# A change to a kernel

A Trainium2 kernel in Tile for eight cores. Each change is traced through the code before it is run; then its result is given, and at the end why.

## The inputs

From the reference program:

~~~python
kernel_name = 'mk_adaln_d1_jaxref_r8_88c12a'
_drawn_inputs = setup_float32
def setup_float32(seed: int=0):
    np.random.seed(seed)
    _w = jnp.asarray
    def _L0_attn_setup():
        import math
        import jax, jax.numpy as jnp
        import numpy as np
        B, T, D = (2, 256, 256)
        NH, NKV = (32, 8)
        HD = D // NH
        key = jax.random.key(0)
        kx, kq, kk, kv, ko = jax.random.split(key, 5)
        s = 1.0 / math.sqrt(D)
        return {'x': jax.random.normal(kx, (B, T, D), dtype=jnp.float32), 'wq': jax.random.normal(kq, (D, NH * HD), dtype=jnp.float32) * s, 'wk': jax.random.normal(kk, (D, NKV * HD), dtype=jnp.float32) * s, 'wv': jax.random.normal(kv, (D, NKV * HD), dtype=jnp.float32) * s, 'wo': jax.random.normal(ko, (NH * HD, D), dtype=jnp.float32) * s}
    _L0_attn_in = _L0_attn_setup()
    def _L0_ffn_setup():
        import jax, jax.numpy as jnp
        import numpy as np
        TOP_K = 4
        key = jax.random.key(0)
        ks = jax.random.split(key, 8)
        B, S, D, E, H, HS = (2, 256, 256, 16, 128, 512)
        scaled = lambda k, shape, fan: jax.random.normal(k, shape, jnp.float32) * fan ** (-0.5)
        return {'x': jax.random.normal(ks[0], (B, S, D), jnp.float32), 'w_router': scaled(ks[1], (D, E), D), 'we1': scaled(ks[2], (E, D, H), D), 'we3': scaled(ks[3], (E, D, H), D), 'we2': scaled(ks[4], (E, H, D), H), 'ws1': scaled(ks[5], (D, HS), D), 'ws3': scaled(ks[6], (D, HS), D), 'ws2': scaled(ks[7], (HS, D), HS)}
    _L0_ffn_in = _L0_ffn_setup()
    _L0_c = _w((lambda *s: np.random.randn(*s).astype(np.float32) * 0.05)(2, 256))
    _L0_wmod = _w((lambda *s: np.random.randn(*s).astype(np.float32) * 0.05)(256, 6 * 256) * 256 ** (-0.5))
    _d = {'L0_attn_x': _L0_attn_in['x'], 'L0_attn_wq': _L0_attn_in['wq'], 'L0_attn_wk': _L0_attn_in['wk'], 'L0_attn_wv': _L0_attn_in['wv'], 'L0_attn_wo': _L0_attn_in['wo'], 'L0_ffn_w_router': _L0_ffn_in['w_router'], 'L0_ffn_we1': _L0_ffn_in['we1'], 'L0_ffn_we3': _L0_ffn_in['we3'], 'L0_ffn_we2': _L0_ffn_in['we2'], 'L0_ffn_ws1': _L0_ffn_in['ws1'], 'L0_ffn_ws3': _L0_ffn_in['ws3'], 'L0_ffn_ws2': _L0_ffn_in['ws2'], 'L0_c': _L0_c, 'L0_wmod': _L0_wmod}
    _x0 = _d['L0_attn_x']
    _d['L0_attn_x'] = jax.random.normal(jax.random.fold_in(jax.random.key(0), 1), (2, 1024, 256), dtype=_x0.dtype)
    del _x0
    return _d
def setup_float32(seed=0):
    import zlib
    import numpy as np
    out = dict(_drawn_inputs(seed))
    spreads = {}
    factors = {}
    for name, (base, spread) in spreads.items():
        noise = np.random.default_rng([zlib.crc32(name.encode()), seed]).standard_normal(out[name].shape)
        drawn = base * np.exp(spread * noise) if base else spread * noise
        out[name] = jnp.asarray(drawn.astype(out[name].dtype))
    for name, factor in factors.items():
        out[name] = (out[name] * factor).astype(out[name].dtype)
    return out
def setup_inputs():
    return {k: jnp.asarray(v).astype(jnp.bfloat16) for k, v in setup_float32(0).items()}
~~~

## The kernel

This version passes the check below.

~~~python
import concourse.bass as bass
from concourse import mybir
from concourse.libnrt import (
    PhysicalAddress,
    get_dma_mask_from_physical,
    logical_to_physical_core_id,
)
BF = mybir.dt.bfloat16
F32 = mybir.dt.float32
ACT = mybir.ActivationFunctionType
ALU = mybir.AluOpType
AX = mybir.AxisListType
ENG = mybir.EngineType
ALL8 = ("core_a", "core_b", "hbm")
QUAD = ("core_b", "hbm")
EPS = 1e-5
def input_shard_spec():
    return {
        "L0_attn_x": ("core_a", None, None),
        "L0_c": ("core_a", None),
        "L0_attn_wq": (None, QUAD),
        "L0_attn_wk": (None, QUAD),
        "L0_attn_wv": (None, QUAD),
    }
def core_plan(arm):
    me = arm.logical
    base = me - me % 8
    phys = [
        logical_to_physical_core_id(base + r, arm.node_id_4, trn_type="TRN2")
        for r in range(8)
    ]
    masks = [get_dma_mask_from_physical(phys[me % 8], p) for p in phys]
    return me % 8, phys, masks
def pick(mask, n, taken=0):
    free = [e for e in range(16) if (mask & ~taken) >> e & 1]
    assert len(free) >= n
    return sum(1 << e for e in free[:n])
CHUNKS = [[(0, 1), (2, 3)], [(4, 5)], [(6, 7)]]
def kernel(tc, ins, outs):
    nc = tc.nc
    x_d = ins["L0_attn_x"]
    out_d = outs[0]
    V, S, G, T, SY = nc.vector, nc.scalar, nc.gpsimd, nc.tensor, nc.sync
    n_of = [sum(32 * len(g) for g in c) for c in CHUNKS]
    where = {}
    for ci, c in enumerate(CHUNKS):
        off = 0
        for g in c:
            for qi in g:
                where[qi] = (ci, g, off)
            off += 32 * len(g)
    pid = SY.partition_id()
    rq = pid % 4
    with (
        tc.sbuf_pool(name="const", bufs=1) as cp,
        tc.sbuf_pool(name="work", bufs=2) as wp,
        tc.psum_pool(name="ps_s", bufs=2) as ps_s,
        tc.psum_pool(name="ps_o", bufs=1) as ps_o,
        tc.psum_pool(name="ps_m", bufs=3) as ps_m,
    ):
        yall = [cp.tile([n, 4, 64], BF, name=f"yall{i}") for i, n in enumerate(n_of)]
        gath = [cp.tile([n, 8, 256], BF, name=f"gath{i}") for i, n in enumerate(n_of)]
        def mt(shape, dt, name):
            return ps_m.tile(shape, dt, name=name, tag="m")
        xsb = cp.tile([128, 8, 256], BF, name="xsb")
        xt = x_d[0].rearrange("(t p) d -> p t d", p=128)
        ccol = cp.tile([128, 2], BF, name="ccol")
        wqr = cp.tile([128, 2, 64], BF, name="wqr")
        wkr = cp.tile([128, 2, 16], BF, name="wkr")
        wv = cp.tile([128, 2, 16], BF, name="wv")
        wmod = cp.tile([128, 2, 1536], BF, name="wmod")
        wmv = ins["L0_wmod"].rearrange("(p k) c -> p k c", k=2)
        warm = cp.tile([1, 2], F32, name="warm")
        SY.dma_start(out=xsb[:, 0:1, :], in_=xt[:, 0:1, :])
        S.dma_start(out=ccol[:], in_=ins["L0_c"].rearrange("o (p k) -> (o p) k", k=2))
        S.dma_start(out=wqr[:], in_=ins["L0_attn_wq"].rearrange("(p k) c -> p k c", k=2))
        SY.dma_start(out=wmod[:, :, 0:512], in_=wmv[:, :, 0:512])
        SY.dma_start(out=wkr[:], in_=ins["L0_attn_wk"].rearrange("(p k) c -> p k c", k=2))
        SY.dma_start(out=xsb[:, 1:2, :], in_=xt[:, 1:2, :])
        SY.dma_start(out=wv[:], in_=ins["L0_attn_wv"].rearrange("(p k) c -> p k c", k=2))
        SY.dma_start(out=xsb[:, 2:4, :], in_=xt[:, 2:4, :])
        SY.dma_start(out=xsb[:, 4:8, :], in_=xt[:, 4:8, :])
        wo = cp.tile([128, 2, 256], BF, name="wo")
        wr = cp.tile([128, 2, 2, 16], BF, name="wr")
        w1 = cp.tile([128, 16, 2, 128], BF, name="w1")
        w3 = cp.tile([128, 16, 2, 128], BF, name="w3")
        w2 = cp.tile([128, 16, 256], BF, name="w2")
        s1 = cp.tile([128, 2, 512], BF, name="s1")
        s3 = cp.tile([128, 2, 512], BF, name="s3")
        s2 = cp.tile([128, 4, 256], BF, name="s2")
        SY.dma_start(out=wmod[:, :, 512:1536], in_=wmv[:, :, 512:1536])
        SY.dma_start(out=wo[:], in_=ins["L0_attn_wo"].rearrange("(p k) c -> p k c", k=2))
        for h in range(2):
            SY.dma_start(out=wr[:, :, h, :], in_=ins["L0_ffn_w_router"].rearrange("(p k) c -> p k c", k=2))
        SY.dma_start(out=s1[:], in_=ins["L0_ffn_ws1"].rearrange("(p k) c -> p k c", k=2))
        SY.dma_start(out=s3[:], in_=ins["L0_ffn_ws3"].rearrange("(p k) c -> p k c", k=2))
        xres = []
        for ci, c in enumerate(CHUNKS):
            t = cp.tile([n_of[ci], 256], BF, name=f"xres{ci}")
            off = 0
            for g in c:
                L = 32 * len(g)
                xv = x_d[0, 128 * g[0] : 128 * g[0] + 4 * L, :].rearrange("(r i) d -> r i d", r=4)
                SY.dma_start(out=t[off : off + L, :], in_=xv[bass.ds(rq, 1), :, :].rearrange("o i d -> (o i) d"))
                off += L
            xres.append(t)
        SY.dma_start(out=w1[:], in_=ins["L0_ffn_we1"].rearrange("e (p k) h -> p e k h", k=2))
        SY.dma_start(out=w3[:], in_=ins["L0_ffn_we3"].rearrange("e (p k) h -> p e k h", k=2))
        SY.dma_start(out=s2[:], in_=ins["L0_ffn_ws2"].rearrange("(e p) d -> p e d", p=128))
        SY.dma_start(out=w2[:], in_=ins["L0_ffn_we2"].rearrange("e p d -> p e d"))
        identf = cp.tile([128, 128], F32, name="identf")
        ident = cp.tile([128, 128], BF, name="ident")
        idle = cp.tile([128, 512], BF, name="idle")
        V.memset(idle[:], 0.0)
        mhalf = cp.tile([128, 2], F32, name="mhalf")
        V.memset(mhalf[:], -0.5)
        wqp = cp.tile([128, 2, 2, 128], BF, name="wqp")
        wkp = cp.tile([128, 2, 128], BF, name="wkp")
        V.memset(wqp[:], 0.0)
        V.memset(wkp[:], 0.0)
        vaug = cp.tile([128, 8, 2, 32], BF, name="vaug")
        V.memset(vaug[:], 0.0)
        V.memset(vaug[:, :, :, 8:9], 1.0)
        G.memset(identf[:], 1.0)
        G.affine_select(out=identf[:], in_=identf[:], pattern=[[-1, 128]], compare_op=ALU.is_equal, fill=0.0, base=0, channel_multiplier=1)
        V.tensor_copy(ident[:], identf[:])
        fold = cp.tile([128, 2, 9], BF, name="fold")
        iw = ident[:].rearrange("p (t g z) -> p t g z", g=2, z=32)
        for t in range(2):
            for sg, z0 in ((1.0, 0), (-1.0, 16)):
                for kk in range(2):
                    qd = wqp[:, kk].rearrange("p j (g t z) -> p t j g z", g=2, t=2)[:, t, :, :, z0 : z0 + 8]
                    qs = wqr[:, kk, :].rearrange("p (g t j d) -> p t j g d", g=2, t=2, j=2)[:, t]
                    V.tensor_scalar_mul(qd, qs, sg)
                kd = wkp[:].rearrange("p k (g t z) -> p t k g z", g=2, t=2)[:, t, :, :, z0 : z0 + 8]
                V.tensor_scalar_mul(kd, wkr[:].rearrange("p k (g d) -> p k g d", g=2), sg)
        msk = cp.tile([128, 2], F32, name="msk")
        iz = identf[:].rearrange("p (g t z) -> p t g z", g=2, t=2)
        for t in range(2):
            V.reduce_sum(msk[:, t : t + 1], iz[:, t], axis=AX.XY)
        th_c = cp.tile([128, 2], F32, name="th_c")
        sc = cp.tile([128, 2], F32, name="sc")
        sch = cp.tile([128, 2], F32, name="sch")
        sc_hi = cp.tile([128, 2], BF, name="sc_hi")
        sc_lo = cp.tile([128, 2], BF, name="sc_lo")
        S.activation(th_c[:], ccol[:], ACT.Tanh, scale=0.5)
        V.scalar_tensor_tensor(sc[:], th_c[:], 1.0, ccol[:], op0=ALU.add, op1=ALU.mult)
        V.tensor_scalar_mul(sch[:], sc[:], 0.5)
        V.tensor_copy(sc_hi[:], sch[:])
        def vecs(secs, name):
            mvp = mt([128, 4], F32, "mvp")
            for m, sec in enumerate(secs):
                wsec = wmod[:, :, 256 * sec : 256 * sec + 256].rearrange("p k (c l) -> p k l c", l=2)
                for l in range(2):
                    for k in range(2):
                        T.matmul(mvp[:, 2 * m + l : 2 * m + l + 1], lhsT=wsec[:, k, l, :], rhs=sc_hi[:, k : k + 1], start=(k == 0), stop=(k == 1))
            mv = cp.tile([128, 4], F32, name=name)
            V.tensor_copy(mv[:, 0:2], mvp[:, 0:2])
            V.tensor_scalar_add(mv[:, 2:4], mvp[:, 2:4], 1.0)
            return mv
        schb = cp.tile([128, 2, 2, 128], BF, name="schb")
        def gate(sec, name):
            gp = mt([128, 256], F32, "gp")
            n = 0
            for part in range(2):
                for k in range(2):
                    T.matmul(gp[:], lhsT=schb[:, part, k, :], rhs=wmod[:, k, 256 * sec : 256 * sec + 256], start=(n == 0), stop=(n == 3))
                    n += 1
            mag = wp.tile([128, 256], F32, name="mag")
            sg = wp.tile([128, 256], F32, name="sg")
            o = cp.tile([128, 256], F32, name=name)
            S.activation(mag[:], gp[:], ACT.Abs, scale=2.0)
            V.tensor_scalar(sg[:], gp[:], 0.0, 0.5, op0=ALU.is_ge, op1=ALU.subtract)
            V.scalar_tensor_tensor(o[:], mag[:], 0.5, sg[:], op0=ALU.max, op1=ALU.mult)
            return o
        qt = cp.tile([128, 2, 1024], BF, name="qt")
        kt = cp.tile([128, 2, 1024], BF, name="kt")
        blocks = [(0,), (1,), (2, 3), (4, 5), (6, 7)]
        stq = cp.tile([128, 5], F32, name="stq")
        stk = cp.tile([128, 5], F32, name="stk")
        def pre(bi):
            tiles = blocks[bi]
            L = len(tiles)
            t0, n = tiles[0], 128 * L
            tok = slice(128 * t0, 128 * t0 + n)
            mvs = wp.tile([128, 2, 2], F32, name="mvs")
            for i, t in enumerate(tiles):
                st = wp.tile([128, 6], F32, name="st")
                V.bn_stats(st[:], xsb[:, t, :])
                V.bn_aggr(mvs[:, i, :], st[:])
            ve = wp.tile([128, 2], F32, name="ve")
            rstd = wp.tile([128, 2], F32, name="rstd")
            V.tensor_scalar_add(ve[:, :L], mvs[:, :L, 1], EPS)
            G.tensor_tensor(rstd[:, :L], ve[:, :L], mhalf[:, :L], op=ALU.pow)
            xn = wp.tile([128, 2, 256], BF, name="xn")
            for i, t in enumerate(tiles):
                V.tensor_scalar(xn[:, i, :], xsb[:, t, :], mvs[:, i, 0:1], rstd[:, i : i + 1], op0=ALU.subtract, op1=ALU.mult)
            yield
            hp = mt([128, 2, 256], BF, "hp")
            for i in range(L):
                xv = xn[:, i, :].rearrange("p (c k) -> p k c", k=2)
                for k in range(2):
                    T.transpose(hp[:, k, 128 * i : 128 * i + 128], xv[:, k, :], ident[:])
            ht = wp.tile([128, 2, 256], BF, name="ht")
            for k in range(2):
                if bi < 2 and k == 0:
                    S.activation(ht[:, k, :n], hp[:, k, :n], ACT.Identity, bias=mva[:, k : k + 1], scale=mva[:, 2 + k : 3 + k])
                else:
                    V.tensor_scalar(ht[:, k, :n], hp[:, k, :n], mva[:, 2 + k : 3 + k], mva[:, k : k + 1], op0=ALU.mult, op1=ALU.add)
            yield
            kp = mt([128, 256], F32, "kp")
            for k in range(2):
                T.matmul(kp[:, :n], lhsT=wkp[:, k, :], rhs=ht[:, k, :n], start=(k == 0), stop=(k == 1))
            S.activation(kt[:, 1, tok], kp[:, :n], ACT.Copy, scale=msk[:, 1:2])
            V.tensor_scalar(kt[:, 0, tok], kp[:, :n], msk[:, 0:1], -1.0e30, op0=ALU.mult, op1=ALU.max, accum_out=stk[:, bi : bi + 1])
            qp = mt([128, 2, 256], F32, "qp")
            for j in range(2):
                for k in range(2):
                    T.matmul(qp[:, j, :n], lhsT=wqp[:, k, j, :], rhs=ht[:, k, :n], start=(k == 0), stop=(k == 1))
            V.tensor_scalar(qt[:, :, tok], qp[:, :, :n], 0.0, -1.0e30, op0=ALU.add, op1=ALU.max, accum_out=stq[:, bi : bi + 1])
            vp = mt([128, 2, 2, 8], F32, "vp")
            for i in range(L):
                for k in range(2):
                    T.matmul(vp[:, i, :, :], lhsT=ht[:, k, 128 * i : 128 * i + 128], rhs=wv[:, k, :], start=(k == 0), stop=(k == 1))
            V.tensor_copy(vaug[:, t0 : t0 + L, :, 0:8], vp[:, :L])
            yield
        scale = 0.5 * 8.0 ** -0.5
        def spin(out):
            T.matmul(out, lhsT=idle[:, :128], rhs=idle[:], start=True, stop=True)
        def scores(qi, c, fill):
            sp = ps_s.tile([128, 2, 512], F32, name="sp")
            if fill:
                spin(sp[:, 0, :])
            for t in range(2):
                for g in range(2):
                    T.matmul(
                        sp[:, g, 256 * t : 256 * t + 256].rearrange("p (j q) -> p j q", j=2), lhsT=kt[64 * g : 64 * g + 64, t, 128 * c : 128 * c + 128],
                        rhs=qt[64 * g : 64 * g + 64, :, 128 * qi : 128 * qi + 128], start=True, stop=True)
            p = wp.tile([128, 2, 512], BF, name="p", bufs=6)
            S.activation(p[:], sp[:], ACT.Exp, scale=scale)
            if c == qi:
                pv = p[:].rearrange("p g (j q) -> p (g j) q", q=128)
                G.affine_select(out=pv, in_=pv, pattern=[[0, 8], [1, 128]], compare_op=ALU.is_ge, fill=0.0, base=0, channel_multiplier=-1)
            return p
        def values(op, qi, c, p):
            for g in range(2):
                o = 32 * (2 * (c % 2) + g)
                T.matmul(
                    op[o : o + 32, :], lhsT=vaug[:, c, g, :], rhs=p[:, g, :],
                    start=(c < 2), stop=(c + 2 > qi), skip_group_check=True)
        ybuf = {}
        def finish_q(op, qi):
            rows = 128 if qi else 64
            osb = wp.tile([128, 512], BF, name="osb")
            V.tensor_copy(osb[:rows, :], op[:rows, :])
            return osb, rows
        def make_y(osb, rows, qi):
            tp = mt([128, 4, 2, 9], F32, "tp")
            for j in range(4):
                T.matmul(tp[:, j, :, :], lhsT=osb[:rows, 128 * j : 128 * j + 128], rhs=fold[:rows, :, :], start=True, stop=True)
            ci, grp, off = where[qi]
            i = grp.index(qi)
            if i == 0:
                ybuf[grp] = wp.tile([128, 2, 64], BF, name="y")
            y = ybuf[grp]
            rec = wp.tile([128, 4, 2, 1], F32, name="rec")
            V.reciprocal(rec[:], tp[:, :, :, 8:9])
            yv = y[:, i, :].rearrange("p (g j d) -> p j g d", g=2, j=4)
            for g in range(2):
                V.tensor_tensor(yv[:, :, g, :], tp[:, :, g, 0:8], rec[:, :, g, :].broadcast_to([128, 4, 8]), op=ALU.mult)
            return i == len(grp) - 1
        def send_y(cc, sem, grp):
            ci, _, off = where[grp[0]]
            y = ybuf[grp]
            L = 32 * len(grp)
            for arm in tc.SwitchCoreId([ENG.Pool], n=256):
                rank, phys, masks = core_plan(arm)
                b4, s = rank - rank % 4, rank % 4
                taken, trs = 0, []
                for r in range(4):
                    m = pick(masks[b4 + r], 4, taken)
                    taken |= m
                    pa = PhysicalAddress.from_phys(phys[b4 + r])
                    lo = L * r % 128
                    trs.append(bass.RemoteDMATransfer(
                        dma_engine_mask=m,
                        srcs=[y[lo : lo + L, L * r // 128, :]],
                        dsts=[bass.Dst(yall[ci][off : off + L, s, :], rid=pa.rid, pnc=pa.pnc, write_sem=sem.sem)],
                    ))
                cc.remote_dma_fused(trs)
        folds = {}
        def ffn(cc, ci):
            n = n_of[ci]
            W = 128 // n
            yield
            yield
            cc.wait_inc(ysem[ci], 16 * len(CHUNKS[ci]), acquire=[yall[ci][:]])
            yield
            ytp = mt([128, 2, n], BF, "ytp")
            yv = yall[ci][:].rearrange("p s e -> p (s e)").rearrange("p (c k) -> p k c", k=2)
            for k in range(2):
                T.transpose(ytp[:, k, :], yv[:, k, :], ident[:n, :n])
            yt = wp.tile([128, 2, n], BF, name="yt")
            V.tensor_copy(yt[:], ytp[:])
            yield
            ap = mt([n, 256], F32, "ap")
            for k in range(2):
                T.matmul(ap[:], lhsT=yt[:, k, :], rhs=wo[:, k, :], start=(k == 0), stop=(k == 1))
            x1 = wp.tile([n, 256], F32, name="x1")
            V.tensor_tensor(x1[:], ap[:], ga[:n, :], op=ALU.mult)
            V.tensor_tensor(x1[:], x1[:], xres[ci][:], op=ALU.add)
            st = wp.tile([n, 6], F32, name="st2")
            mv2 = wp.tile([n, 2], F32, name="mv2")
            V.bn_stats(st[:], x1[:])
            V.bn_aggr(mv2[:], st[:])
            ve = wp.tile([n, 1], F32, name="ve2")
            rstd = wp.tile([n, 1], F32, name="rstd2")
            V.tensor_scalar_add(ve[:], mv2[:, 1:2], EPS)
            G.tensor_tensor(rstd[:], ve[:], mhalf[:n, 0:1], op=ALU.pow)
            yield
            yield
            xn = wp.tile([n, 256], BF, name="xn2")
            V.tensor_scalar(xn[:], x1[:], mv2[:, 0:1], rstd[:], op0=ALU.subtract, op1=ALU.mult)
            yield
            hp = mt([128, 2, n], BF, "hp2")
            xv = xn[:].rearrange("p (c k) -> p k c", k=2)
            for k in range(2):
                T.transpose(hp[:, k, :], xv[:, k, :], ident[:n, :n])
            ht = wp.tile([128, 2, n], BF, name="ht2")
            for k in range(2):
                V.tensor_scalar(ht[:, k, :], hp[:, k, :], mvb[:, 2 + k : 3 + k], mvb[:, k : k + 1], op0=ALU.mult, op1=ALU.add)
            yield "hold"
            lp = mt([128, 16], F32, "lp")
            wrv = wr[:].rearrange("p k h e -> p k (h e)")
            for w in range(W):
                for k in range(2):
                    T.matmul(lp[w * n : w * n + n, :], lhsT=ht[:, k, :], rhs=wrv[:, k, w * 16 // W : w * 16 // W + 16], start=(k == 0), stop=(k == 1), skip_group_check=True)
            cw = wp.tile([128, 16], F32, name="cw")
            def router():
                lg = wp.tile([128, 16], F32, name="lg")
                V.tensor_copy(lg[:], lp[:])
                m8 = wp.tile([128, 8], F32, name="m8")
                V.max(m8[:], lg[:])
                nm = wp.tile([128, 1], F32, name="nm")
                V.tensor_scalar_mul(nm[:], m8[:, 0:1], -1.0)
                ex = wp.tile([128, 16], F32, name="ex")
                S.activation(ex[:], lg[:], ACT.Exp, bias=nm[:])
                em = wp.tile([128, 16], F32, name="em")
                sm = wp.tile([128, 1], F32, name="sm")
                V.scalar_tensor_tensor(em[:], lg[:], m8[:, 3:4], ex[:], op0=ALU.is_ge, op1=ALU.mult, accum_out=sm[:])
                rs = wp.tile([128, 1], F32, name="rs")
                V.reciprocal(rs[:], sm[:])
                V.tensor_scalar(cw[:], em[:], rs[:], 0.4, op0=ALU.mult, op1=ALU.mult)
            ne, ns = 16 // W, 4 // W
            order = list(range(ne, ne + ns)) + list(range(ne))
            groups = [order[i : i + 2] for i in range(0, ne + ns, 2)]
            if W == 4:
                groups = [[ne], [0, 1], [2, 3]]
            gt = wp.tile([128, ne + ns, 128], BF, name="gt")
            last = ci == len(CHUNKS) - 1
            def products(slots):
                ab = mt([128, 2, 256], F32, "ab")
                for x, (we, ws) in enumerate(((w1, s1), (w3, s3))):
                    for k in range(2):
                        for w in range(W):
                            m = len(slots)
                            if slots[0] >= ne:
                                c0 = 128 * (ns * w + slots[0] - ne)
                                rhs = ws[:, k, c0 : c0 + 128 * m]
                                o = ab[w * n : w * n + n, x, : 128 * m]
                            else:
                                e0 = w * ne + slots[0]
                                rhs = we[:, e0 : e0 + m, k, :]
                                o = ab[w * n : w * n + n, x, : 128 * m].rearrange("p (e h) -> p e h", h=128)
                            T.matmul(o, lhsT=ht[:, k, :], rhs=rhs, start=(k == 0), stop=(k == 1), skip_group_check=True)
                return ab
            def gated(slots, ab, gg, at):
                wd = 128 * len(slots)
                th = wp.tile([128, 256], F32, name="th", bufs=3)
                S.activation(th[:, :wd], ab[:, 0, :wd], ACT.Tanh, scale=0.5)
                u = wp.tile([128, 256], F32, name="u", bufs=3)
                V.scalar_tensor_tensor(u[:, :wd], th[:, :wd], 1.0, ab[:, 0, :wd], op0=ALU.add, op1=ALU.mult)
                if slots[0] >= ne:
                    V.scalar_tensor_tensor(gg[:, at : at + wd], u[:, :wd], 0.1, ab[:, 1, :wd], op0=ALU.mult, op1=ALU.mult)
                else:
                    for i, sl in enumerate(slots):
                        c = slice(128 * i, 128 * i + 128)
                        V.scalar_tensor_tensor(gg[:, at + 128 * i : at + 128 * i + 128], u[:, c], cw[:, sl : sl + 1], ab[:, 1, c], op0=ALU.mult, op1=ALU.mult)
            def turn(slots, gg):
                gp = mt([128, 4, 128], BF, "gp2")
                for i in range(len(slots)):
                    T.transpose(gp[:, i, :], gg[:, 128 * i : 128 * i + 128], ident[:])
                i = 0
                while i < len(slots):
                    m = 1
                    while i + m < len(slots) and slots[i + m] == slots[i] + m:
                        m += 1
                    if last:
                        S.copy(gt[:, slots[i] : slots[i] + m, :], gp[:, i : i + m, :])
                    else:
                        V.tensor_copy(gt[:, slots[i] : slots[i] + m, :], gp[:, i : i + m, :])
                    i += m
            prev = None
            done, gg, turns = [], None, []
            for gi in range(len(groups) + 1):
                if gi < len(groups):
                    ab = products(groups[gi])
                    if gi == 0:
                        router()
                if prev:
                    if gg is None:
                        gg = wp.tile([128, 512], BF, name="gg", bufs=3)
                    gated(*prev, gg, 128 * len(done))
                    done += prev[0]
                if turns:
                    yield
                    turn(*turns.pop())
                if len(done) >= 3 or gi == len(groups):
                    turns.append((done, gg))
                    done, gg = [], None
                prev = (groups[gi], ab) if gi < len(groups) else None
                yield
            turn(*turns.pop())
            yield
            acc = mt([128, 256], F32, "moe")
            for i, sl in enumerate(order):
                for w in range(W):
                    rw = w2[:, w * ne + sl, :] if sl < ne else s2[:, w * ns + sl - ne, :]
                    T.matmul(acc[w * n : w * n + n, :], lhsT=gt[:, sl, w * n : w * n + n], rhs=rw, start=(i == 0), stop=(i == ne + ns - 1), skip_group_check=True)
                if i % 4 == 3 and i < ne + ns - 1:
                    yield
            xo = wp.tile([n, 256], BF, name="xo")
            if W == 1:
                t2 = wp.tile([128, 256], F32, name="t2f")
                V.tensor_tensor(t2[:], acc[:], gb[:], op=ALU.mult)
                V.tensor_tensor(xo[:], t2[:], x1[:], op=ALU.add)
            else:
                t2 = wp.tile([128, 256], BF, name="t2")
                V.tensor_tensor(t2[:], acc[:], gb[:], op=ALU.mult)
                if W not in folds:
                    f = cp.tile([128, n], BF, name=f"fold{W}")
                    V.tensor_tensor(f[:], ident[:, 0:n], ident[:, n : 2 * n], op=ALU.add)
                    for w in range(2, W):
                        V.tensor_tensor(f[:], f[:], ident[:, w * n : w * n + n], op=ALU.add)
                    folds[W] = f
                fp = mt([n, 256], F32, "fp")
                T.matmul(fp[:], lhsT=folds[W][:], rhs=t2[:], start=True, stop=True)
                V.tensor_tensor(xo[:], fp[:], x1[:], op=ALU.add)
            send_out(cc, osem[ci], ci, xo)
            store(cc, osem[ci], ci)
        def send_out(cc, sem, ci, xo):
            for arm in tc.SwitchCoreId([ENG.Pool], n=256):
                rank, phys, masks = core_plan(arm)
                pa = PhysicalAddress.from_phys(phys[0])
                cc.remote_dma_fused([bass.RemoteDMATransfer(
                    dma_engine_mask=pick(masks[0], 8),
                    srcs=[xo[:]],
                    dsts=[bass.Dst(gath[ci][:, rank, :], rid=pa.rid, pnc=pa.pnc, write_sem=sem.sem)],
                )])
        def store(cc, sem, ci):
            for arm in tc.SwitchCoreId([ENG.Pool, ENG.SP], n=256):
                rank, phys, masks = core_plan(arm)
                if rank == 0:
                    cc.wait_inc(sem, 64, acquire=[gath[ci][:]])
                    off = 0
                    for g in CHUNKS[ci]:
                        L = 32 * len(g)
                        for b in range(2):
                            ov = out_d[b, 128 * g[0] : 128 * g[0] + 4 * L, :].rearrange("(s i) d -> i s d", s=4)
                            SY.dma_start(out=ov, in_=gath[ci][off : off + L, 4 * b : 4 * b + 4, :])
                        off += L
        with tc.collective(
            replica_groups=[list(range(8))],
            shared_outs=[t[:] for t in yall + gath],
            sems=2 * len(CHUNKS),
        ) as cc:
            ysem, osem = cc.sems[: len(CHUNKS)], cc.sems[len(CHUNKS) :]
            with tc.manual_schedule(engines={ENG.PE, ENG.Activation}):
                pres = [pre(bi) for bi in range(len(blocks))]
                next(pres[0])
                for _ in range(3):
                    dm = mt([128, 512], F32, "dm")
                    for _ in range(4):
                        spin(dm[:])
                mva = vecs((0, 1), "mva")
                next(pres[0])
                next(pres[1])
                next(pres[0])
                V.tensor_tensor(fold[:], iw[:, 0, :, 0:9], iw[:, 1, :, 0:9], op=ALU.add)
                next(pres[1])
                def prep():
                    nonlocal ga, gb, mvb
                    next(pres[1])
                    next(pres[2])
                    yield
                    for bi in range(2, len(blocks)):
                        next(pres[bi])
                        if bi + 1 < len(blocks):
                            next(pres[bi + 1])
                        yield
                        next(pres[bi])
                        if bi == 2:
                            V.tensor_copy(schb[:, 0, :, :], sc_hi[:].unsqueeze(2).broadcast_to([128, 2, 128]))
                            V.tensor_tensor(sc_lo[:], sch[:], sc_hi[:], op=ALU.subtract)
                            V.tensor_copy(schb[:, 1, :, :], sc_lo[:].unsqueeze(2).broadcast_to([128, 2, 128]))
                        yield
                    ga = gate(2, "ga")
                    yield
                    mvb = vecs((3, 4), "mvb")
                    yield
                    gb = gate(5, "gb")
                    prep_busy[0] = False
                ga = gb = mvb = None
                bg = [prep()]
                units = [(qi, c) for qi in range(8) for c in range(qi + 1)]
                ops = {}
                pend, todo = [], []
                def flush():
                    qi = pend[0][0]
                    batch = [w for w in pend if w[0] == qi][:2]
                    if len(batch) < 2 and batch[0][1] != qi:
                        return
                    del pend[: len(batch)]
                    for _, c, p in batch:
                        if c == 0:
                            ops[qi] = ps_o.tile([128, 512], F32, name="op")
                        values(ops[qi], qi, c, p)
                    if c == qi:
                        todo.append((qi, finish_q(ops[qi], qi)))
                def after():
                    while todo:
                        qi, (osb, rows) = todo.pop(0)
                        if make_y(osb, rows, qi):
                            ci, grp, off = where[qi]
                            send_y(cc, ysem[ci], grp)
                            if grp == CHUNKS[ci][-1]:
                                bg.append(ffn(cc, ci))
                held, prep_busy = [], [True]
                def background():
                    for b in bg[:2]:
                        if b is not bg[0] and b in held:
                            continue
                        step = next(b, "end")
                        if step == "end":
                            bg.remove(b)
                        elif step == "hold":
                            held.append(b)
                for qi, c in units:
                    p = scores(qi, c, not (bg and (bg[0] in held or prep_busy[0])))
                    after()
                    if len(pend) >= 2:
                        flush()
                    pend.append((qi, c, p))
                    background()
                while pend:
                    flush()
                    after()
                while bg:
                    background()
~~~

## The check

Each version is built for the chip and then run in the instruction-level simulator with its race detector on. The run must end, and the outputs must be finite and agree with the reference within bounds. A version can fail by a data race, a semaphore race, a deadlock, NaN or inf, wrong values, a read of memory that it has not written, or a refusal by the build. The simulator fills memory that was never written with NaN and refuses most reads of bytes that still belong to an earlier tile. Tile gives a tile its slot at its first write; tiles of one tag take their slots in the order in which the code first writes them, while other ready work may be reordered; a deadlock over slots is found when the kernel is built.

## Change 1, to the kernel above

~~~diff
--- before.py
+++ after.py
@@ -54,6 +54,7 @@
     with (
         tc.sbuf_pool(name="const", bufs=1) as cp,
         tc.sbuf_pool(name="work", bufs=2) as wp,
+        tc.tile_pool(name="dram", bufs=1, space=bass.MemoryType.DRAM) as dp,
         tc.psum_pool(name="ps_s", bufs=2) as ps_s,
         tc.psum_pool(name="ps_o", bufs=1) as ps_o,
         tc.psum_pool(name="ps_m", bufs=3) as ps_m,
@@ -81,7 +82,7 @@
         SY.dma_start(out=xsb[:, 2:4, :], in_=xt[:, 2:4, :])
         SY.dma_start(out=xsb[:, 4:8, :], in_=xt[:, 4:8, :])
         wo = cp.tile([128, 2, 256], BF, name="wo")
-        wr = cp.tile([128, 2, 2, 16], BF, name="wr")
+        wr = cp.tile([128, 2, 16], BF, name="wr")
         w1 = cp.tile([128, 16, 2, 128], BF, name="w1")
         w3 = cp.tile([128, 16, 2, 128], BF, name="w3")
         w2 = cp.tile([128, 16, 256], BF, name="w2")
@@ -90,8 +91,7 @@
         s2 = cp.tile([128, 4, 256], BF, name="s2")
         SY.dma_start(out=wmod[:, :, 512:1536], in_=wmv[:, :, 512:1536])
         SY.dma_start(out=wo[:], in_=ins["L0_attn_wo"].rearrange("(p k) c -> p k c", k=2))
-        for h in range(2):
-            SY.dma_start(out=wr[:, :, h, :], in_=ins["L0_ffn_w_router"].rearrange("(p k) c -> p k c", k=2))
+        SY.dma_start(out=wr[:], in_=ins["L0_ffn_w_router"].rearrange("(p k) c -> p k c", k=2))
         SY.dma_start(out=s1[:], in_=ins["L0_ffn_ws1"].rearrange("(p k) c -> p k c", k=2))
         SY.dma_start(out=s3[:], in_=ins["L0_ffn_ws3"].rearrange("(p k) c -> p k c", k=2))
         xres = []
@@ -288,10 +288,8 @@
                         dsts=[bass.Dst(yall[ci][off : off + L, s, :], rid=pa.rid, pnc=pa.pnc, write_sem=sem.sem)],
                     ))
                 cc.remote_dma_fused(trs)
-        folds = {}
         def ffn(cc, ci):
             n = n_of[ci]
-            W = 128 // n
             yield
             yield
             cc.wait_inc(ysem[ci], 16 * len(CHUNKS[ci]), acquire=[yall[ci][:]])
@@ -330,121 +328,109 @@
             for k in range(2):
                 V.tensor_scalar(ht[:, k, :], hp[:, k, :], mvb[:, 2 + k : 3 + k], mvb[:, k : k + 1], op0=ALU.mult, op1=ALU.add)
             yield "hold"
-            lp = mt([128, 16], F32, "lp")
-            wrv = wr[:].rearrange("p k h e -> p k (h e)")
-            for w in range(W):
-                for k in range(2):
-                    T.matmul(lp[w * n : w * n + n, :], lhsT=ht[:, k, :], rhs=wrv[:, k, w * 16 // W : w * 16 // W + 16], start=(k == 0), stop=(k == 1), skip_group_check=True)
-            cw = wp.tile([128, 16], F32, name="cw")
+            lp = mt([n, 16], F32, "lp")
+            for k in range(2):
+                T.matmul(lp[:], lhsT=ht[:, k, :], rhs=wr[:, k, :], start=(k == 0), stop=(k == 1))
+            last = ci == len(CHUNKS) - 1
+            cbs = wp.tile([128, 16, n], BF, name="cbs")
+            m = 256 // n
+            groups = [list(range(e, e + m)) for e in list(range(16, 20, m)) + list(range(0, 16, m))]
+            gg = wp.tile([128, 20, n], BF, name="gg")
+            cw = wp.tile([n, 16], BF, name="cw")
             def router():
-                lg = wp.tile([128, 16], F32, name="lg")
+                lg = wp.tile([n, 16], F32, name="lg")
                 V.tensor_copy(lg[:], lp[:])
-                m8 = wp.tile([128, 8], F32, name="m8")
+                m8 = wp.tile([n, 8], F32, name="m8")
                 V.max(m8[:], lg[:])
-                nm = wp.tile([128, 1], F32, name="nm")
+                nm = wp.tile([n, 1], F32, name="nm")
                 V.tensor_scalar_mul(nm[:], m8[:, 0:1], -1.0)
-                ex = wp.tile([128, 16], F32, name="ex")
+                ex = wp.tile([n, 16], F32, name="ex")
                 S.activation(ex[:], lg[:], ACT.Exp, bias=nm[:])
-                em = wp.tile([128, 16], F32, name="em")
-                sm = wp.tile([128, 1], F32, name="sm")
+                em = wp.tile([n, 16], F32, name="em")
+                sm = wp.tile([n, 1], F32, name="sm")
                 V.scalar_tensor_tensor(em[:], lg[:], m8[:, 3:4], ex[:], op0=ALU.is_ge, op1=ALU.mult, accum_out=sm[:])
-                rs = wp.tile([128, 1], F32, name="rs")
+                rs = wp.tile([n, 1], F32, name="rs")
                 V.reciprocal(rs[:], sm[:])
                 V.tensor_scalar(cw[:], em[:], rs[:], 0.4, op0=ALU.mult, op1=ALU.mult)
-            ne, ns = 16 // W, 4 // W
-            order = list(range(ne, ne + ns)) + list(range(ne))
-            groups = [order[i : i + 2] for i in range(0, ne + ns, 2)]
-            if W == 4:
-                groups = [[ne], [0, 1], [2, 3]]
-            gt = wp.tile([128, ne + ns, 128], BF, name="gt")
-            last = ci == len(CHUNKS) - 1
-            def products(slots):
+            def spread():
+                if last:
+                    for h in range(2):
+                        cb = mt([128, 8, n], F32, "cb")
+                        for e in range(8):
+                            T.matmul(cb[:, e, :], lhsT=cw[:, 8 * h + e : 8 * h + e + 1].broadcast_to([n, 128]), rhs=ident[:n, :n], start=True, stop=True)
+                        S.copy(cbs[:, 8 * h : 8 * h + 8, :], cb[:])
+                else:
+                    cp_ = mt([16, n], BF, "cwp")
+                    T.transpose(cp_[:], cw[:], ident[:n, :n])
+                    cwt = wp.tile([16, n], BF, name="cwt")
+                    V.tensor_copy(cwt[:], cp_[:])
+                    cd = dp.tile([16, n], BF, name=f"cd{ci}")
+                    SY.dma_start(out=cd[:], in_=cwt[:])
+                    SY.dma_start(out=cbs[:], in_=cd[:].partition_broadcast(128))
+            def products(grp):
                 ab = mt([128, 2, 256], F32, "ab")
                 for x, (we, ws) in enumerate(((w1, s1), (w3, s3))):
-                    for k in range(2):
-                        for w in range(W):
-                            m = len(slots)
-                            if slots[0] >= ne:
-                                c0 = 128 * (ns * w + slots[0] - ne)
-                                rhs = ws[:, k, c0 : c0 + 128 * m]
-                                o = ab[w * n : w * n + n, x, : 128 * m]
-                            else:
-                                e0 = w * ne + slots[0]
-                                rhs = we[:, e0 : e0 + m, k, :]
-                                o = ab[w * n : w * n + n, x, : 128 * m].rearrange("p (e h) -> p e h", h=128)
-                            T.matmul(o, lhsT=ht[:, k, :], rhs=rhs, start=(k == 0), stop=(k == 1), skip_group_check=True)
+                    for i, e in enumerate(grp):
+                        for k in range(2):
+                            lw = we[:, e, k, :] if e < 16 else ws[:, k, 128 * (e - 16) : 128 * (e - 16) + 128]
+                            T.matmul(ab[:, x, i * n : i * n + n], lhsT=lw, rhs=ht[:, k, :], start=(k == 0), stop=(k == 1))
                 return ab
-            def gated(slots, ab, gg, at):
-                wd = 128 * len(slots)
+            def gated(grp, ab):
                 th = wp.tile([128, 256], F32, name="th", bufs=3)
-                S.activation(th[:, :wd], ab[:, 0, :wd], ACT.Tanh, scale=0.5)
+                S.activation(th[:], ab[:, 0, :], ACT.Tanh, scale=0.5)
                 u = wp.tile([128, 256], F32, name="u", bufs=3)
-                V.scalar_tensor_tensor(u[:, :wd], th[:, :wd], 1.0, ab[:, 0, :wd], op0=ALU.add, op1=ALU.mult)
-                if slots[0] >= ne:
-                    V.scalar_tensor_tensor(gg[:, at : at + wd], u[:, :wd], 0.1, ab[:, 1, :wd], op0=ALU.mult, op1=ALU.mult)
+                V.scalar_tensor_tensor(u[:], th[:], 1.0, ab[:, 0, :], op0=ALU.add, op1=ALU.mult)
+                go = gg[:, grp[0] : grp[0] + m, :].rearrange("p e n -> p (e n)")
+                if grp[0] >= 16:
+                    V.scalar_tensor_tensor(go, u[:], 0.1, ab[:, 1, :], op0=ALU.mult, op1=ALU.mult)
                 else:
-                    for i, sl in enumerate(slots):
-                        c = slice(128 * i, 128 * i + 128)
-                        V.scalar_tensor_tensor(gg[:, at + 128 * i : at + 128 * i + 128], u[:, c], cw[:, sl : sl + 1], ab[:, 1, c], op0=ALU.mult, op1=ALU.mult)
-            def turn(slots, gg):
-                gp = mt([128, 4, 128], BF, "gp2")
-                for i in range(len(slots)):
-                    T.transpose(gp[:, i, :], gg[:, 128 * i : 128 * i + 128], ident[:])
-                i = 0
-                while i < len(slots):
-                    m = 1
-                    while i + m < len(slots) and slots[i + m] == slots[i] + m:
-                        m += 1
-                    if last:
-                        S.copy(gt[:, slots[i] : slots[i] + m, :], gp[:, i : i + m, :])
-                    else:
-                        V.tensor_copy(gt[:, slots[i] : slots[i] + m, :], gp[:, i : i + m, :])
-                    i += m
+                    V.tensor_tensor(go, u[:], ab[:, 1, :], op=ALU.mult)
+            def weigh(e0, e1):
+                V.tensor_tensor(gg[:, e0:e1, :], gg[:, e0:e1, :], cbs[:, e0:e1, :], op=ALU.mult)
             prev = None
-            done, gg, turns = [], None, []
             for gi in range(len(groups) + 1):
                 if gi < len(groups):
                     ab = products(groups[gi])
                     if gi == 0:
                         router()
                 if prev:
-                    if gg is None:
-                        gg = wp.tile([128, 512], BF, name="gg", bufs=3)
-                    gated(*prev, gg, 128 * len(done))
-                    done += prev[0]
-                if turns:
-                    yield
-                    turn(*turns.pop())
-                if len(done) >= 3 or gi == len(groups):
-                    turns.append((done, gg))
-                    done, gg = [], None
+                    gated(*prev)
+                    if prev[0][-1] in (7, 15) and not last:
+                        weigh(prev[0][-1] - 7, prev[0][-1] + 1)
                 prev = (groups[gi], ab) if gi < len(groups) else None
                 yield
-            turn(*turns.pop())
-            yield
-            acc = mt([128, 256], F32, "moe")
-            for i, sl in enumerate(order):
-                for w in range(W):
-                    rw = w2[:, w * ne + sl, :] if sl < ne else s2[:, w * ns + sl - ne, :]
-                    T.matmul(acc[w * n : w * n + n, :], lhsT=gt[:, sl, w * n : w * n + n], rhs=rw, start=(i == 0), stop=(i == ne + ns - 1), skip_group_check=True)
-                if i % 4 == 3 and i < ne + ns - 1:
-                    yield
+                if gi == 0:
+                    spread()
+                if last and gi in (2, 4):
+                    weigh(8 * (gi // 2) - 8, 8 * (gi // 2))
+            if last:
+                pass
             xo = wp.tile([n, 256], BF, name="xo")
-            if W == 1:
-                t2 = wp.tile([128, 256], F32, name="t2f")
+            order = list(range(16, 20)) + list(range(16))
+            if n == 128:
+                acc = mt([n, 256], F32, "moe")
+                for i, e in enumerate(order):
+                    rw = w2[:, e, :] if e < 16 else s2[:, e - 16, :]
+                    T.matmul(acc[:], lhsT=gg[:, e, :], rhs=rw, start=(i == 0), stop=(i == 19))
+                    if i % 4 == 3 and i < 19:
+                        yield
+                t2 = wp.tile([n, 256], F32, name="t2f")
                 V.tensor_tensor(t2[:], acc[:], gb[:], op=ALU.mult)
                 V.tensor_tensor(xo[:], t2[:], x1[:], op=ALU.add)
             else:
-                t2 = wp.tile([128, 256], BF, name="t2")
-                V.tensor_tensor(t2[:], acc[:], gb[:], op=ALU.mult)
-                if W not in folds:
-                    f = cp.tile([128, n], BF, name=f"fold{W}")
-                    V.tensor_tensor(f[:], ident[:, 0:n], ident[:, n : 2 * n], op=ALU.add)
-                    for w in range(2, W):
-                        V.tensor_tensor(f[:], f[:], ident[:, w * n : w * n + n], op=ALU.add)
-                    folds[W] = f
-                fp = mt([n, 256], F32, "fp")
-                T.matmul(fp[:], lhsT=folds[W][:], rhs=t2[:], start=True, stop=True)
+                acc = mt([128, 2, n], F32, "moet")
+                for h in range(2):
+                    for i, e in enumerate(order):
+                        rw = w2[:, e, 128 * h : 128 * h + 128] if e < 16 else s2[:, e - 16, 128 * h : 128 * h + 128]
+                        T.matmul(acc[:, h, :], lhsT=rw, rhs=gg[:, e, :], start=(i == 0), stop=(i == 19))
+                    if h == 0:
+                        yield
+                t2 = wp.tile([128, 2, n], BF, name="t2")
+                for h in range(2):
+                    S.activation(t2[:, h, :], acc[:, h, :], ACT.Copy, scale=gbc[:, h : h + 1])
+                fp = mt([n, 256], BF, "fp")
+                for h in range(2):
+                    T.transpose(fp[:, 128 * h : 128 * h + 128], t2[:, h, :], ident[:])
                 V.tensor_tensor(xo[:], fp[:], x1[:], op=ALU.add)
             send_out(cc, osem[ci], ci, xo)
             store(cc, osem[ci], ci)
@@ -489,7 +475,7 @@
                 V.tensor_tensor(fold[:], iw[:, 0, :, 0:9], iw[:, 1, :, 0:9], op=ALU.add)
                 next(pres[1])
                 def prep():
-                    nonlocal ga, gb, mvb
+                    nonlocal ga, gb, mvb, gbc
                     next(pres[1])
                     next(pres[2])
                     yield
@@ -509,8 +495,15 @@
                     mvb = vecs((3, 4), "mvb")
                     yield
                     gb = gate(5, "gb")
+                    one = cp.tile([1, 1], F32, name="one")
+                    V.memset(one[:], 1.0)
+                    gbp = mt([128, 2], F32, "gbp")
+                    for h in range(2):
+                        T.matmul(gbp[:, h : h + 1], lhsT=gb[0:1, 128 * h : 128 * h + 128], rhs=one[:], start=True, stop=True)
+                    gbc = cp.tile([128, 2], F32, name="gbc")
+                    V.tensor_copy(gbc[:], gbp[:])
                     prep_busy[0] = False
-                ga = gb = mvb = None
+                ga = gb = mvb = gbc = None
                 bg = [prep()]
                 units = [(qi, c) for qi in range(8) for c in range(qi + 1)]
                 ops = {}
~~~

### Trace

1. The hunks in order.
   - A DRAM pool `dp` (`bufs=1`) is added.
   - `wr` becomes `[128, 2, 16]` and is loaded by one DMA instead of two.
   - `folds` and `W` go.
   - `lp` becomes `[n, 16]`. New tiles are `cbs [128, 16, n]`, `gg [128, 20, n]` and a bf16 `cw [n, 16]`, with lists `groups` and a count `m`.
   - The `router()` tiles go from 128 rows to n.
   - `spread()` is new: PSUM `cb` or `cwp` (tag "m"), `cwt`, and DRAM `cd{ci}`.
   - `products` and `gated` now give hidden units on partitions and tokens on the free axis. `turn`, `gt` and the old `gg` go; `weigh` multiplies `gg` by `cbs`.
   - The loop has new call sites for `spread` and `weigh`.
   - The output sum is split: n == 128 uses `moe`; otherwise `moet`, `t2`, `gbc` and a transpose into `fp`.
   - `prep` adds `one`, `gbp` and `gbc`.

2. Sizes. `n_of = [sum(32 * len(g) for g in c) for c in CHUNKS]` gives 128, 64, 64. Then `m` is 2, 4, 4. For n = 128 the groups are [16,17], [18,19], [0,1] to [14,15], ten in all. For n = 64 they are [16..19], [0..3], [4..7], [8..11], [12..15], five in all. `last` holds only for ci = 2, so n = 64 there.

3. `wr` and `lp`. The DMA fills all of `wr[:]`, and the reader takes `wr[:, k, :]`, shape [128, 16]. With `lhsT=ht[:, k, :]` ([128, n]) the output is [n, 16]. Shapes agree and the bytes are written. `cw` is n by 16, written by the last `V.tensor_scalar` of `router()`, which is called at gi = 0 before the yield that precedes `spread()`. Closed by `if gi == 0: router()`.

4. `spread()` for chunks 0 and 1. The transpose takes [n, 16] to [16, n] in bf16, each row starting on a word with even n, so the pairs described by the Trainium skill's PSUM page are aligned. V copies to `cwt`, one DMA writes `cd`, and a second reads it with a partition broadcast. Two DMAs on one queue are not ordered by the queue, as the DMA page of the Trainium skill says; the order needed is a wait on the first DMA's semaphore. `cd` is a tile of a Tile pool, so the write-then-read dependency is tracked through the tile and gets that wait. `cd0` and `cd1` are separate tiles. No fault here.

5. `spread()` for chunk 2. `cb` is 8 × 64 fp32 = 2 KiB, one bank. Each matmul is a complete group with start and stop, so a later start clears bits but no partial sum is outstanding. The stationary operand is a zero-step broadcast of one column; its partitions still come from dim 0. Multiplying by the identity gives `cb[p, e, t] = cw[t, 8h+e]`. `S.copy` writes eight experts of `cbs` per trip, so all 16 are filled. Slots of tag "m": one live `ab` and two `cb` make three, and the Activation copies precede the next `gated`. Closed.

6. `products`. `ab` is one bank; i * n + n reaches 256 at most for both sizes. Each (x, i) group finishes its two k matmuls before the next begins. `lw` is `[128, 128]` from `w1`, `w3`, `s1` or `s3`, giving hidden × tokens. Closed. `gated` writes `gg[:, grp[0] : grp[0] + m, :]`, that is, only its own group.

7. Weighing in chunks 0 and 1. The call follows `gated(*prev)` and fires when the last expert is 7 or 15. For n = 128 it fires after [6,7] and [14,15]; for n = 64 after [4..7] and [12..15]. Earlier groups of each half were gated on earlier trips. `cbs` was emitted by `spread()` after gi = 0, before gi = 1's gating. Closed for these two chunks.

8. Weighing in chunk 2: are experts 0 to 7 all gated when `if last and gi in (2, 4)` fires at gi = 2? By hand:
   - gi = 0: products of [16..19]; `prev` was None, so nothing is gated; then `spread()`.
   - gi = 1: products of [0..3]; `gated` on [16..19].
   - gi = 2: products of [4..7]; `gated` on [0..3]; yield; then `weigh(8 * 1 - 8, 8 * 1)` = `weigh(0, 8)`.
   - gi = 3: `gated` on [4..7].
   - gi = 4: `gated` on [8..11]; yield; `weigh(8, 16)`.
   - gi = 5: `gated` on [12..15].

   So `weigh(0, 8)` reads `gg[:, 0:8, :]` while `gg[:, 4:8, :]` has no writer yet. The same holds for `gg[:, 12:16, :]` at gi = 4. Neither read can be moved after its writer: the later `gated` is a later write in program order, and the tracking orders it after the read.

9. What is in those bytes? `gg` comes from `wp`, `bufs=2`, one tag. Chunk 0's `gg` takes one slot, chunk 1's the other, chunk 2's the slot reused from chunk 0. The bytes of experts 4 to 7 in the new tile are offsets 512 to 1023, which held chunk 0's experts 2 and 3. They were not written under the new tile, so they belong to an earlier tile, and the simulator refuses such a read. Were it let through, the value would be finite stale data, then overwritten by `gated` with unweighted products; experts 4 to 7 and 12 to 15 would enter the sum without their router weights, and chunk 2 would be wrong. The read comes first.

10. Remaining places: the output path. n == 128: `lhsT=gg[:, e, :]` and `rw` [128, 256] give [128, 256], with the 20 matmuls forming one group from start at i = 0 to stop at i = 19. For n = 64, `moet` runs h = 0 to completion before h = 1 starts in the same bank, so the clear harms nothing. `t2` is [128, 2, 64], `fp` is bf16 [64, 256] through two transposes of width 128, matching a bf16 input. Closed.

11. `gbc`. `gb` rows are equal because `schb` is broadcast across columns, so row 0 carries the gate. `lhsT=gb[0:1, ...]` and `one` are fp32, both on partition 0, contraction 1, and the result is [128, 1]. `gbc` is bound through `nonlocal` and initialised to None before `prep` runs. ffn of chunk 1 reads it after its hold, which lasts until that ffn is itself `bg[0]`, with `prep` gone. Closed. SBUF growth is about 18 KiB of new `cbs` and `gg` against about 13 KiB removed, so no sum is needed.

12. Forecast. The only fault found is the last chunk's weighing, one group too early. It does not depend on scheduling, since program order itself puts the read before the write. Chunks 0 and 1 trace clean, and no build rule was seen broken. The first symptom expected is the read of `gg[:, 4:8, :]` in bytes not written under that tile; wrong values would be what remained if that were not caught.

Verdict before the run: it reads memory that it has not written, or goes out of bounds (chance of passing: 3 in 100).

### Result

The version read memory that it had not written, or went out of bounds.

~~~text
concourse.bass_interp.WorkerFailure: Worker process crashed during simulation: 1 (exit code 1), 2 (exit code 1), 3 (exit code 1), 4 (exit code 1), 5 (exit code 1), 7 (exit code 1), 8 (exit code 1)
Worker 1 raised RuntimeError: Attempt to read data for sbuf tensor gg_3172 (id: 228) accessed memory that's potentially conflicting with
- gg_1263 (line 338, id: 133)
(The other workers' errors are in this exception's `raised`, and on stderr.)
~~~

## Trying a fix

Step 8 found it: `weigh(0, 8)` at gi = 2 reads experts 4 to 7 ungated. The reader `gg_3172` is chunk 2's tile, and the earlier owner `gg_1263` (line 338, id 133) is likely chunk 0's, as step 9 describes. The repair must weigh after gi = 3 and 5.

~~~diff
--- before.py
+++ after.py
@@ -402,5 +402,5 @@
                 if gi == 0:
                     spread()
-                if last and gi in (2, 4):
+                if last and gi in (3, 5):
                     weigh(8 * (gi // 2) - 8, 8 * (gi // 2))
             if last:
~~~

`gi // 2` is 1 at gi = 3 and 2 at gi = 5, so the ranges stay 0 to 8 and 8 to 16, now after the `gated` calls on [4..7] and [12..15]. The loop does reach gi = 5, and the `moet` matmuls follow it. No tile is added. The remaining risk is in the parts the crash hid: chunk 2's weighted sum, its `moet` output path, and bf16 rounding of `cw`, `cbs` and `fp` against the bounds. Chance of passing: 90 in 100.

The patched version passed the check.

The run confirms that chunk 2 reads its experts only after their `gated` writes, and that the router weights, `moet` and the bf16 roundings stay within bounds; the patched version was not run on a chip. The patch cures the fault in both calls that the one call site makes, and keeps the batched weighing. The weighing of each half moves one trip later, the second to after the last trip's yield. The call for chunks 0 and 1 needs no mending.

## Why change 1 failed

The deciding rule is stated with the check: most reads of bytes that still belong to an earlier tile are refused, this one among them. `gg` has two slots in `wp`, so the third tile likely takes chunk 0's.

Before the change, `gated` applied `cw` in the same instruction that wrote the product, so no separate weighing could come too early. A chip would be harmed by the code's own order: experts 4 to 7 and 12 to 15 would be overwritten unweighted and enter the last chunk's sum without router weights.

The trace in hindsight. Step 8 decided it by walking gi = 0 to 5 in the last chunk, and step 9 added the slot reuse that gives the message its form. Both hold, as do the sums of 18 KiB added and 13 KiB removed in step 11. The patched version leaves the DRAM round trip, the broadcast operand, `moet` and `gbc` unchanged, so its pass closes those doubts for the check only.

To carry over. When a loop consumes results one trip behind their production, list which groups have been written at each trip before accepting a batch read that spans several groups, and repeat the list for each chunk size.
